# A change to a kernel

A Trainium2 kernel in raw Bass for eight cores. Each change is traced through the code before it is run; then its result is given, and at the end why.

## The inputs

The reference program's inputs, by name, type and shape, before any split over the cores:

~~~text
x: float32 [16, 128, 256]
cond_2048: float32 [16, 256]
L0_cond_Wq: float32 [128, 128]
L0_cond_Wk: float32 [128, 128]
L0_cond_Wv: float32 [128, 128]
L0_cond_b: float32 [1]
L0_attn_w_kv_down: float32 [256, 64]
L0_attn_w_kv_up_k: float32 [64, 256]
L0_attn_w_kv_up_v: float32 [64, 256]
L0_attn_w_q_down: float32 [256, 128]
L0_attn_w_q_up: float32 [128, 256]
L0_attn_w_k_rope: float32 [256, 16]
L0_attn_w_q_rope: float32 [256, 16]
L0_attn_w_out: float32 [256, 256]
L0_cond2_coupling: float32 [256, 256]
L0_cond2_bias: float32 [256]
L0_ffn_gate_w: float32 [256, 768]
L0_ffn_up_w: float32 [256, 768]
L0_ffn_down_w: float32 [768, 256]
L0_ffn_gate_scale: float32 [768]
L0_ffn_up_scale: float32 [768]
L0_ffn_down_scale: float32 [256]
L1_cond_W_ih: float32 [256, 768]
L1_cond_W_hh: float32 [256, 768]
L1_cond_b_ih: float32 [768]
L1_cond_b_hh: float32 [768]
L1_attn_qkv_w: float32 [768, 256]
L1_attn_qkv_norm_w: float32 [256]
L1_attn_proj_w: float32 [256, 256]
L1_attn_proj_norm_w: float32 [256]
L1_attn_norm_w: float32 [256]
L1_attn_s: float32 [16]
L1_ffn_w_gate_up: float32 [1408, 256]
L1_ffn_w_down: float32 [256, 704]
~~~

## The kernel

This version passes the check below. Parts that the changes do not touch are left out, as marked.

~~~python
import itertools
import math
from collections import defaultdict
from contextlib import ExitStack
import numpy as np
from concourse import mybir
F32, BF16 = mybir.dt.float32, mybir.dt.bfloat16
I32 = mybir.dt.int32
ALU = mybir.AluOpType
ACT = mybir.ActivationFunctionType
AX = mybir.AxisListType
P = 128
CORES = 8
ALL_B = 16
B, S, D = ALL_B // CORES, 128, 256
# ... lines 16 to 19 left out
def tiles_of(nc, ctx, loads):
    return {name: ctx.enter_context(nc.sbuf_tensor(name, shape, F32)) for name, shape, _ in loads}
def count_of(loads):
    return 16 * sum(len(sources) for _, _, sources in loads)
def load(sp, io, tiles, loads, done):
    for name, shape, sources in loads:
        for n, source in enumerate(sources):
            tile = tiles[name][:, n] if len(sources) > 1 else tiles[name][:]
            src = io[source] if len(io[source].shape) > 1 else io[source].partition_broadcast(P)
            sp.dma_start(tile, src).then_inc(done, 16)
def leading(tile, pattern, **sizes):
    return tile.bitcast(BF16)[:, 1::2].rearrange(pattern, **sizes)
def attention_stage(nc, io, x1, scan, ready, next_loaded, last, last_loaded):
    assert B == 2, "the batches of a core are the two halves of the free dimension"
    UNITS = 8
    HEADS = 4 * UNITS
# ... lines 36 to 38 left out
    MAX_AT = {3: (8, 9)} | {k: (k + 6,) for k in range(4, HEADS - 6)}
    STACKS = [(0, False, 0), (0, False, 1), (0, True, 0), (0, True, 1), (1, False, None), (1, True, None),
              (2, False, None), (2, True, None), (3, False, None), (3, True, None)]
    FRONT = {0: 0, 1: 7, 2: 3, 3: 5, 4: 0, 5: 7}
    STACK_AFTER = {3: 6, 5: 7, 7: 8, 9: 9}
    NEEDED = {0: 3, 1: 4, 2: 6, 3: 6, 4: 8, 5: 8, 6: 10, 7: 10}
    USERS = [user for k in range(HEADS) for user in
             [("head", k)] + ([("stack", STACK_AFTER[k])] if k in STACK_AFTER else [])]
# ... lines 47 to 57 left out
    with ExitStack() as ctx:
# ... lines 59 to 66 left out
        wv, stack_cols = first[:, 2 * P:3 * P], first[:, 3 * P:3 * P + 4]
# ... lines 68 to 72 left out
        ident_b, ident_f = last["ident"], last["ident_f"]
# ... lines 74 to 78 left out
        wvu = sb("a_wvu", [KVC, 256])
        wout = sb("a_wout", [P, 2, 256])
        wout_lead, wout_rest = (
            leading(wout[:].rearrange("p c n -> p (c n)"), "p (c n) -> p c n", c=2), sb("a_wout_rest", [P, 2, 256], BF16))
        p1 = sb("a_p1", [P, 4, 2, 256])
        k2, q2 = sb("a_k2", [P, 4, 2, P]), sb("a_q2", [P, 4, 2, P])
        stack_q, stack_k = (t[:].rearrange("p g a s -> p (g a s)").bitcast(BF16).rearrange(
            "p (g a t) -> p g a t", g=4, a=2) for t in (q2, k2))
        t16 = sb("a_t16", [2, 2, B * 256])
        t_hi = sb("a_t_hi", [2, B * 256], BF16)
        aux_rows = sb("a_aux_rows", [2, B, 256], BF16)
        x_in, x_m = sb("a_x_in", [P, 2, 256]), sb("a_x_m", [P, 2, 256])
        hi = sb("a_hi", [P, 2, 512], BF16)
        v1_hi = sb("a_v1_hi", [P, 4, H, DH1 + 1], BF16)
        v1_mid = sb("a_v1_mid", [P, 4, H, DH1 + 1], BF16)
        q_max = sb("a_q_max", [P, 2, 256], BF16)
        nm = sb("a_nm", [P, 2, 4, 2])
        mcol = sb("a_mcol", [P, 2, 2, 4, 32], BF16)
        p1_mid = sb("a_p1_mid", [P, 4, 2, 256], BF16)
        p1_hi = leading(p1[:].rearrange("p r a t -> p (r a t)"), "p (r a t) -> p r a t", r=4, a=2)
        rec = sb("a_rec", [P, 2, 2, 4])
        y = sb("a_y", [P, 2, 2, P])
        kvl, ql = sb("a_kvl", [KVC, 256]), sb("a_ql", [P, 256])
        rope_turned, rope = sb("a_rope_turned", [ROPE, 256]), sb("a_rope", [P, 2, 256])
        k2_mid, q2_mid = sb("a_k2_mid", [P, 4, 2, P], BF16), sb("a_q2_mid", [P, 4, 2, P], BF16)
        k2_hi, q2_hi = (leading(t[:].rearrange("p g a s -> p (g a s)"), "p (g a s) -> p g a s", g=4, a=2)
                        for t in (k2, q2))
        v2_hi, v2_mid = sb("a_v2_hi", [P, 2, H, DH2 + 1], BF16), sb("a_v2_mid", [P, 2, H, DH2 + 1], BF16)
        nm2 = sb("a_nm2", [P, 2, 4])
        mcol2 = sb("a_mcol2", [P, 2, 4, 32], BF16)
        max2 = sb("a_max2", [P, 2, P], BF16)
        p2, p2_mid = sb("a_p2", [P, 2, 4, P]), sb("a_p2_mid", [P, 2, 4, P], BF16)
        p2_hi = leading(p2[:].rearrange("p a g s -> p (a g s)"), "p (a g s) -> p a g s", a=2, g=4)
        rec2 = sb("a_rec2", [P, 2, 4])
        o2 = sb("a_o2", [P, 2, H, DH2])
        o2t, o2t_rest = sb("a_o2t", [P, 2, 2, P]), sb("a_o2t_rest", [P, 2, 2, P], BF16)
        o2t_lead = leading(o2t[:].rearrange("p c a n -> p (c a n)"), "p (c a n) -> p c a n", c=2, a=2)
        ps = ctx.enter_context(nc.psum_tensor("a_ps", [P, 8, 512], F32))
        v_bank, turned = ps[:, 6, :], ps[:, 3, 0:P].bitcast(BF16)
        sums = [ps[:, 0, :], ps[:, 7, :]]
        loaded, setup, consts_ready = sem("a_loaded"), sem("a_setup"), sem("a_consts_ready")
        row_loaded, first_loaded, others_loaded = sem("a_row_loaded"), sem("a_first_loaded"), sem("a_others_loaded")
        x_loaded, ident_loaded, early_loaded = sem("a_x_loaded"), sem("a_ident_loaded"), sem("a_early_loaded")
        r_c_loaded = sem("a_r_c_loaded")
        mask_loaded, x_m_ready, c_hi_ready = sem("a_mask_loaded"), sem("a_x_m_ready"), sem("a_c_hi_ready")
        halves_ready, magic_ready, rounded = sem("a_halves_ready"), sem("a_magic_ready"), sem("a_rounded")
        rests_ready, iota_ready = sem("a_rests_ready"), sem("a_iota_ready")
        lag_ready, neg_s_ready, decay_ready = sem("a_lag_ready"), sem("a_neg_s_ready"), sem("a_decay_ready")
        proj, hi_ready, mid_ready = sem("a_proj"), sem("a_hi_ready"), sem("a_mid_ready")
        v_proj, v_ready, v_hi_ready = sem("a_v_proj"), sem("a_v_ready"), sem("a_v_hi_ready")
        p1m_ready, p2m_ready, v2_hi_ready = sem("a_p1m_ready"), sem("a_p2m_ready"), sem("a_v2_hi_ready")
        q2_mid_ready, k2_mid_ready = sem("a_q2_mid_ready"), sem("a_k2_mid_ready")
        s1, max_done = sem("a_s1"), sem("a_max_done")
        mcol_hi, mcol_ready, mrow, qmax_ready = sem("a_mcol_hi"), sem("a_mcol_ready"), sem("a_mrow"), sem("a_qmax_ready")
        s2, p1_ready, p1_used = sem("a_s2"), sem("a_p1_ready"), sem("a_p1_used")
        y_ready, o2t_rest_ready, wout_rest_ready = sem("a_y_ready"), sem("a_o2t_rest_ready"), sem("a_wout_rest_ready")
        lat, lat_ready = sem("a_lat"), sem("a_lat_ready")
        rope_turned_ready, rope_done, rope_ready = sem("a_rope_turned_ready"), sem("a_rope_done"), sem("a_rope_ready")
        kq2, kq2_ready = sem("a_kq2"), sem("a_kq2_ready")
        v2p, v2_ready = sem("a_v2p"), sem("a_v2_ready")
        t1, red2_done, mcol2_hi, max2_done = sem("a_t1"), sem("a_red2_done"), sem("a_mcol2_hi"), sem("a_max2_done")
        mrow2, max2_ready = sem("a_mrow2"), sem("a_max2_ready")
        t2, p2_ready, o2_done, o2_ready = sem("a_t2"), sem("a_p2_ready"), sem("a_o2_done"), sem("a_o2_ready")
        o2t_done, o2t_ready, y2 = sem("a_o2t_done"), sem("a_o2t_ready"), sem("a_y2")
        chain, pool_chain, x1_loaded = sem("a_chain"), sem("a_pool_chain"), sem("a_x1_loaded")
        aux_ready, aux_k_ready, pick_ready, wout_loaded = sem("a_aux_ready"), sem("a_aux_k_ready"), sem("a_pick_ready"), sem("a_wout_loaded")
        SETUP, CONSTS_READY = 6, 1
        block = ctx.enter_context(nc.Block())
        CONSTS = [(pick_f, "pick"), (rope_w, "rope_w"), (turns, "turns"),
                  (spread, "spread"), (wkvd, "wkvd"), (wqd, "wqd"), (wku, "wku"), (wqu, "wqu"), (wvu, "wvu")]
        EARLY, COLUMNS, LATER = SCAN_LOADS[:1], SCAN_LOADS[1:2], SCAN_LOADS[2:]
        magic = magic_of(last)
        gru = [(scan["g_ih"], ready["ih_hi"], ready["ih_mid"]), (scan["c_w"], ready["hh_hi"], ready["hh_mid"])]
        w_f, w8 = scan["g_w_f"], ready["w8"]
        CHUNKS, CHUNK = 3, 2 * FF0 // 3
        QK_ORDER = [(0, False), (1, False), (0, True), (1, True), (2, False), (3, False), (2, True), (3, True)]
        QK_BANKS = (4, 5, 6, 7, 6, 7, 6, 7)
        def heads2(u):
            gp, rp, par = u // 4, u // 2 % 2, u % 2
            return gp, rp, par
# ... lines 159 to 168 stand in the diff
            sp.dma_start(others[:], io["others"]).then_inc(others_loaded, 16)
            load(sp, io, scan, EARLY, r_c_loaded)
            sp.dma_start(wout[:], io["wout"]).then_inc(wout_loaded, 16)
            for tile, name in CONSTS:
                sp.dma_start(tile[:], io[name]).then_inc(loaded, 16)
            load(sp, io, scan, LATER, next_loaded)
            sp.dma_start(x1[:], io["x_fsb"]).then_inc(x1_loaded, 16)
            load(sp, io, last, LAST_LOADS, last_loaded)
        @block.gpsimd
        def _(pool):
            pool.memset(v1_hi[:], 1.0).then_inc(setup, 1)
            pool.memset(mcol[:], 0.0).then_inc(setup, 1)
            pool.memset(v1_mid[:], 0.0).then_inc(setup, 1)
            pool.memset(v2_hi[:], 1.0).then_inc(setup, 1)
            pool.memset(v2_mid[:], 0.0).then_inc(setup, 1)
            pool.memset(mcol2[:], 0.0).then_inc(setup, 1)
            pool.memset(last["ones"][:], 1.0).then_inc(iota_ready, 1)
            pool.memset(last["minus_round"][:], -ROUND).then_inc(iota_ready, 1)
            pool.iota(lag[:], [[1, P]], base=0, channel_multiplier=-1,
                      allow_small_or_imprecise_dtypes=True).then_inc(iota_ready, 1)
            pool.wait_ge(row_loaded, 16)
            nc.gpsimd.tensor_copy(aux_k[:], aux_f).then_inc(aux_k_ready, 1)
            pool.wait_ge(iota_ready, 3)
            nc.gpsimd.tensor_scalar(causal[:], lag[:], 0.0, None, ALU.is_ge).then_inc(lag_ready, 1)
            pool.wait_ge(lag_ready, 1)
            nc.gpsimd.tensor_scalar(lag[:], lag[:], 0.0, None, ALU.max).then_inc(lag_ready, 1)
            pool.wait_ge(ident_loaded, 16)
            nc.gpsimd.tensor_copy(ident_b[:], ident_f[:]).then_inc(consts_ready, 1)
            linked = [0]
            def link(ins):
                linked[0] += 1
                ins.then_inc(pool_chain, 1)
                pool.wait_ge(pool_chain, linked[0])
            pool.wait_ge(early_loaded, count_of(COLUMNS))
            scan_constants(nc, scan, ready, link)
            def split_max(u):
                pool.wait_ge(max_done, 4 * u + 4)
                if u >= 2:
                    pool.wait_ge(mrow, u - 1)
                cols = mcol[:, u % 2, :, :, :]
                negated = nm[:, u % 2, :, :].rearrange("p j a -> p a j")
                nc.gpsimd.tensor_copy(cols[:, :, :, 26], negated).then_inc(mcol_hi, 1)
                pool.wait_ge(mcol_hi, u + 1)
                nc.gpsimd.tensor_tensor(cols[:, :, :, 27], negated, cols[:, :, :, 26],
                                        ALU.subtract).then_inc(mcol_ready, 1)
            def p1_rest(k):
                pool.wait_ge(p1_ready, k + 1)
                if k >= 4:
                    pool.wait_ge(p1_used, k - 3)
                nc.gpsimd.tensor_tensor(p1_mid[:, k % 4], p1[:, k % 4], p1_hi[:, k % 4],
                                        ALU.subtract).then_inc(p1m_ready, 1)
            def scan_weights(n):
                cols = slice(n % CHUNKS * CHUNK, (n % CHUNKS + 1) * CHUNK)
                flat = "p c n -> p (c n)"
                if n < 2 * CHUNKS:
                    w, gru_hi, gru_mid = gru[n // CHUNKS]
                    pool.wait_ge(halves_ready, n // CHUNKS + 1)
                    part = nc.gpsimd.tensor_tensor(gru_mid[:].rearrange(flat)[:, cols], w[:].rearrange(flat)[:, cols],
                                                   gru_hi[:].rearrange(flat)[:, cols], ALU.subtract)
                elif n < 3 * CHUNKS:
                    pool.wait_ge(magic_ready, 1)
                    part = nc.gpsimd.tensor_tensor(w_f[:, 0, cols], w_f[:, 0, cols], magic[:, 0, cols], ALU.add)
                else:
                    pool.wait_ge(rests_ready, n - CHUNKS + 1)
                    part = nc.gpsimd.tensor_tensor(w8[:, 0, cols], w_f[:, 0, cols], magic[:, 0, cols], ALU.subtract)
                part.then_inc(rests_ready, 1)
            pool.wait_ge(setup, SETUP)
            split_max(0)
            c_f, c_hi, c_mid = scan["r_c"], ready["c_hi"], ready["c_mid"]
            pool.wait_ge(c_hi_ready, 1)
            nc.gpsimd.tensor_tensor(c_mid[:], c_f[:], c_hi[:], ALU.subtract).then_inc(c_hi_ready, 1)
            for k in range(HEADS):
                p1_rest(k)
                if k % 4 == 0 and k // 4 + 1 < UNITS:
                    split_max(k // 4 + 1)
            pool.wait_ge(wout_loaded, 16)
            nc.gpsimd.tensor_tensor(wout_rest[:], wout[:], wout_lead, ALU.subtract).then_inc(wout_rest_ready, 1)
            for n in range(2 * CHUNKS):
                scan_weights(n)
            def k2_rest(g):
                pool.wait_ge(kq2_ready, QK_ORDER.index((g, True)) + 1)
                nc.gpsimd.tensor_tensor(k2_mid[:, g], k2[:, g], k2_hi[:, g], ALU.subtract).then_inc(k2_mid_ready, 1)
            def split_max2(u):
                gp, rp, par = heads2(u)
                pool.wait_ge(red2_done, u + 1)
                if u >= 2:
                    pool.wait_ge(mrow2, u - 1)
                cols = mcol2[:, par, 2 * rp:2 * rp + 2, 4 * gp:4 * gp + 4].rearrange("p j (g two) -> p j g two", two=2)
                negated = nm2[:, par, :].rearrange("p (j g) -> p j g", j=2)
                nc.gpsimd.tensor_copy(cols[:, :, :, 0], negated).then_inc(mcol2_hi, 1)
                pool.wait_ge(mcol2_hi, u + 1)
                nc.gpsimd.tensor_tensor(cols[:, :, :, 1], negated, cols[:, :, :, 0],
                                        ALU.subtract).then_inc(max2_done, 1)
            k2_rest(0)
            k2_rest(1)
            split_max2(0)
            beside = iter(range(2 * CHUNKS, 4 * CHUNKS))
            scan_weights(next(beside))
            split_max2(1)
            k2_rest(2)
            k2_rest(3)
            split_max2(2)
            for u in range(UNITS):
                pool.wait_ge(p2_ready, u + 1)
                if u >= 2:
                    pool.wait_ge(o2_done, u - 1)
                nc.gpsimd.tensor_tensor(p2_mid[:, u % 2], p2[:, u % 2], p2_hi[:, u % 2],
                                        ALU.subtract).then_inc(p2m_ready, 1)
                if u + 3 < UNITS:
                    split_max2(u + 3)
                if u in (2, 4, 5):
                    scan_weights(next(beside))
            for n in beside:
                scan_weights(n)
        @block.tensor
        def _(pe):
            pe.wait_ge(setup, 1)
            warm = v1_hi[:].rearrange("p m h d -> p (m h d)")
# ... lines 287 to 292 stand in the diff
                w = w_stack[is_k][0] if g == 0 else w_stack[is_k][1][:, g - 1, :]
                if is_k:
                    nc.tensor.matmul(out, w, x_m[:, batches, :], start=True, stop=False)
                    mm = nc.tensor.matmul(out, aux_k[:], aux_rows[:, batches, :], start=False, stop=True)
                else:
                    mm = nc.tensor.matmul(out, w, x_in[:, batches, :], start=True, stop=True)
                mm.then_inc(proj, 1)
            def bank_released(user):
                at = place_of[user] - 3
                if at < 0:
                    return
                kind, n = USERS[at]
                if kind == "head":
# ... lines 306 to 315 stand in the diff
                                          stack_q[rows, u // 2, u % 2, qt * P:(qt + 1) * P],
                                          stack_k[rows, u // 2, u % 2, :], start=True, stop=True)
                mm.then_inc(s1, 1)
            def max_rows(u):
                pe.wait_ge(mcol_ready, u + 1)
                if u >= 1:
                    pe.wait_ge(qmax_ready, u)
                for qt in range(2):
                    mm = nc.tensor.transpose(turned[:, qt * P:(qt + 1) * P],
                                             mcol[:, u % 2, qt, :, :], ident_b[:])
                mm.then_inc(mrow, 1)
            def scores_for_exp(k):
                u, j = k // 4, k % 4
                if j == 0:
                    pe.wait_ge(qmax_ready, u + 1)
                bank_released(("head", k))
                rows = slice(32 * j, 32 * j + 32)
                for kc in range(2):
                    mm = nc.tensor.matmul(ps[:, bank_of(("head", k)), kc * 256:(kc + 1) * 256],
                                          stack_k[rows, u // 2, u % 2, kc * P:(kc + 1) * P],
                                          q_max[rows, u % 2, :], start=True, stop=True)
                mm.then_inc(s2, 1)
            def values(k):
                u, j = k // 4, k % 4
                g, par = u // 2, u % 2
                if j == 0 and u >= 2:
                    pe.wait_ge(y_ready, u - 1)
                pe.wait_ge(p1m_ready, k + 1)
                terms = ((p1_hi, v1_hi), (p1_hi, v1_mid), (p1_mid, v1_hi))
                for qt in range(2):
                    at = (qt * 4 + j) * (DH1 + 1)
                    for kc in range(2):
                        for n, (pr, v) in enumerate(terms):
                            mm = nc.tensor.matmul(sums[u % 2][:, at:at + DH1 + 1],
                                                  pr[:, k % 4, kc, qt * P:(qt + 1) * P],
# ... lines 351 to 382 stand in the diff
            scores_for_exp(1)
# ... lines 384 to 389 stand in the diff
            scores_for_max(7)
            for k in range(3, HEADS):
                if k % 4 == 3 and k // 4 + 1 < UNITS:
                    max_rows(k // 4 + 1)
                scores_for_exp(k)
# ... lines 395 to 407 stand in the diff
                                          start=kc == 0, stop=kc == 1)
                return mm
            pe.wait_ge(loaded, 16 * len(CONSTS))
            pe.wait_ge(max_done, HEADS)
            pe.wait_ge(qmax_ready, UNITS)
            pe.wait_ge(y_ready, UNITS - 1)
            over_time(1, ROPE, rope_w, 0)
            for k in range(HEADS - LAG, HEADS):
                values(k)
            over_time(2, KVC, wkvd, 0)
            pe.wait_ge(y_ready, UNITS)
            over_time(1, ROPE, rope_w, 1).then_inc(lat, 1)
            over_time(2, KVC, wkvd, 1).then_inc(lat, 1)
            over_time(3, P, wqd, 0)
            over_time(3, P, wqd, 1).then_inc(lat, 1)
            pe.wait_ge(rope_turned_ready, 1)
            for is_k in range(2):
                mm = nc.tensor.matmul(ps[:, 0, is_k * 256:(is_k + 1) * 256], spread[:, is_k, :], rope_turned[:],
                                      start=True, stop=True)
            mm.then_inc(rope_done, 1)
            def queries_keys(n):
                g, is_k = QK_ORDER[n]
                if n >= 4:
                    pe.wait_ge(kq2_ready, n - 1)
                if is_k:
                    mm = nc.tensor.matmul(ps[:, QK_BANKS[n], 0:256], wku[:, g, :], kvl[:], start=True, stop=True)
                else:
                    mm = nc.tensor.matmul(ps[:, QK_BANKS[n], 0:256], wqu[:, g, :], ql[:], start=True, stop=True)
                mm.then_inc(kq2, 1)
            def scores2_for_max(u):
                gp, rp, par = heads2(u)
                if u >= 1:
                    pe.wait_ge(red2_done, u)
                for g in (2 * gp, 2 * gp + 1):
                    for j in (2 * rp, 2 * rp + 1):
                        rows = slice(32 * j, 32 * j + 32)
                        mm = nc.tensor.matmul(ps[:, j % 2, g % 2 * P:(g % 2 + 1) * P], q2_hi[rows, g, par, :],
                                              k2_hi[rows, g, par, :], start=True, stop=True)
                mm.then_inc(t1, 1)
            def max_rows2(u):
                pe.wait_ge(max2_done, u + 1)
                if u >= 1:
                    pe.wait_ge(max2_ready, u)
                nc.tensor.transpose(turned[:, 0:P], mcol2[:, u % 2, :, :], ident_b[:]).then_inc(mrow2, 1)
            def scores2_for_exp(u):
                gp, rp, par = heads2(u)
                pe.wait_ge(max2_ready, u + 1)
                if u == 0:
                    pe.wait_ge(pick_ready, 1)
                if u % 4 == 0:
                    pe.wait_ge(q2_mid_ready, 2 * gp + 2)
                    pe.wait_ge(k2_mid_ready, 2 * gp + 2)
                if u == 1:
                    pe.wait_ge(kq2_ready, 8)
                if u >= 2:
                    pe.wait_ge(p2_ready, u - 1)
                for g in (2 * gp, 2 * gp + 1):
                    for n, (kk, qq) in enumerate(((k2_hi, q2_hi), (k2_hi, q2_mid), (k2_mid, q2_hi), (None, None))):
                        for j in (2 * rp, 2 * rp + 1):
                            rows = slice(32 * j, 32 * j + 32)
                            out = ps[:, 4 + 2 * (u % 2) + j % 2, g % 2 * P:(g % 2 + 1) * P]
                            if n < 3:
                                nc.tensor.matmul(out, kk[rows, g, par, :], qq[rows, g, par, :], start=n == 0, stop=False)
                            else:
                                mm = nc.tensor.matmul(out, pick_b[rows, g, :], max2[rows, par, :], start=False, stop=True)
                mm.then_inc(t2, 1)
            def values2(u):
                gp, rp, par = heads2(u)
                pe.wait_ge(p2m_ready, u + 1)
                if u == 0:
                    pe.wait_ge(v2_ready, 1)
                if u >= 1:
                    pe.wait_ge(o2_ready, u)
                for i in range(4):
                    at = i * (DH2 + 1)
                    head = 4 * (2 * gp + i % 2) + 2 * rp + i // 2
                    for n, (pr, v) in enumerate(((p2_hi, v2_hi), (p2_hi, v2_mid), (p2_mid, v2_hi))):
                        mm = nc.tensor.matmul(ps[:, 2, at:at + DH2 + 1], pr[:, par, i, :],
                                              v[:, par, head, :], start=n == 0, stop=n == 2)
                mm.then_inc(o2_done, 1)
# ... lines 488 to 550 left out
        def _(act):
            act.dma_start(rows[:], io["rows"]).then_inc(row_loaded, 16)
            act.dma_start(first[:], io["first"]).then_inc(first_loaded, 16)
            act.preload_act_table(ACT.Exp)
            act.wait_ge(first_loaded, 16)
            def stack_hi(n):
                act.wait_ge(proj, n + 1)
                if n >= 2:
                    act.wait_ge(mid_ready, n - 1)
# ... lines 560 to 565 left out
            act.wait_ge(v_proj, 2)
            nc.scalar.activation(v1_hi[:, :, :, 0:DH1], v_bank.rearrange("p (m h d) -> p m h d", m=4, d=DH1),
# ... lines 568 to 571 left out
            for k in range(HEADS):
# ... lines 573 to 579 left out
                if k in STACK_AFTER:
                    stack_hi(STACK_AFTER[k])
# ... lines 582 to 585 left out
            for w, gru_hi, _ in gru:
# ... lines 587 to 619 left out
        def _(dve):
# ... lines 621 to 630 left out
            dve.wait_ge(x_loaded, 16)
            dve.wait_ge(mask_loaded, 16)
            for par in range(2):
                nc.vector.scalar_tensor_tensor(out=x_m[:, par, :], in0=x_in[:, par, :], scalar=inv_root,
# ... lines 635 to 641 left out
            def row_max(k):
# ... lines 643 to 646 left out
                nc.vector.tensor_reduce(nm[:, u % 2, j, :], ps[:, 1 + k % 2, :].rearrange("p (a t) -> p a t", a=2),
                                        AX.X, ALU.max, negate=True).then_inc(max_done, 1)
# ... lines 649 to 654 left out
            def normalise(u):
# ... lines 656 to 659 left out
                nc.vector.tensor_tensor(
                    y[:, :, par, 32 * g:32 * g + 32].rearrange("p a (j d) -> p a j d", j=4), o[:, :, :, 0:DH1],
                    rec[:, u % 2, :, :].unsqueeze(3).broadcast_to([P, 2, 4, DH1]), ALU.mult).then_inc(y_ready, 1)
            def stack_mid(n):
                g, is_k, _ = STACKS[n]
# ... lines 665 to 667 left out
                nc.vector.scalar_tensor_tensor(out=stack[:, g, batches_of(n)].rearrange("p a t -> p (a t)"),
                                               in0=hi[:, n % 2, cols], scalar=mid, in1=ps[:, bank_of(("stack", n)), cols],
                                               op0=ALU.mult, op1=ALU.add).then_inc(mid_ready, 1)
            dve.wait_ge(first_loaded, 16)
# ... lines 672 to 679 left out
            nc.vector.tensor_tensor(v1_mid[:, :, :, 0:DH1], v_bank.rearrange("p (m h d) -> p m h d", m=4, d=DH1),
# ... lines 681 to 687 left out
            for k in range(3, HEADS):
                if k % 4 == 3 and k // 4 + 1 < UNITS:
                    add_max(k // 4 + 1)
                if k - 1 in STACK_AFTER:
                    stack_mid(STACK_AFTER[k - 1])
# ... lines 693 to 706 left out
            for _ in float8_magic(0):
# ... lines 708 to 728 left out
            def normalise2(u):
# ... lines 730 to 733 left out
                out = nc.vector.tensor_tensor(
                    o2[:, par, 8 * gp:8 * gp + 8, :].rearrange("p (g j) d -> p j g d", g=2)[:, 2 * rp:2 * rp + 2],
                    o[:, :, 0:DH2].rearrange("p (j g) d -> p j g d", j=2),
                    rec2[:, u % 2, :].rearrange("p (j g) -> p j g", j=2).unsqueeze(3).broadcast_to([P, 2, 2, DH2]),
# ... lines 738 to 796 left out
LAST_BANK = 1
# ... lines 798 to 813 left out
def last_tiles_of(nc, ctx):
# ... lines 815 to 818 left out
    for name, (shape, dt) in shapes.items():
        last[name] = ctx.enter_context(nc.sbuf_tensor("l_" + name, shape, dt))
# ... lines 821 to 823 left out
    last["block"] = ctx.enter_context(nc.sbuf_tensor("l_block", [P, sum(words.values())], F32))
# ... lines 825 to 921 left out
def scan_stage(nc, x1, hidden, tiles, ready, last, layers):
# ... lines 923 to 942 left out
    with ExitStack() as ctx:
# ... lines 944 to 976 left out
        ps = ctx.enter_context(nc.psum_tensor("s_ps", [P, 8, 512], F32))
# ... lines 978 to 983 left out
        def gates_of(bank, tile):
            return ps[:, bank + tile % 2, 0:4 * N].rearrange("p (c s b) -> p c s b", c=4, b=B)
        prep, drive_ready = sem("s_prep"), sem("s_drive_ready")
        coef_ready, float8_done = sem("s_coef_ready"), sem("g_float8_done")
        tanh_ready, sq_ready, mid_ready = sem("r_tanh_ready"), sem("r_sq_ready"), sem("r_mid_ready")
# ... lines 989 to 1065 left out
        def _(sp):
            for half in range(2):
                layers["sync"](sp, half)
        @block.gpsimd
        def _(pool):
            TS, TT = nc.gpsimd.tensor_scalar, nc.gpsimd.tensor_tensor
            def osc(t, i):
                h_i = rec[:, row(t), q_at(i) + 1, :].unsqueeze(1).broadcast_to([P, 2, W])
# ... lines 1074 to 1080 left out
                if i == 0:
# ... lines 1082 to 1084 left out
                    q_pair = rec[:, row(t), q_at(0), :].unsqueeze(1).broadcast_to([P, 2, W])
# ... lines 1086 to 1122 left out
        def _(act):
# ... lines 1124 to 1133 left out
            def last_weights(step):
# ... lines 1135 to 1170 left out
                if 0 <= n < len(BLOCKS):
# ... lines 1172 to 1176 left out
                    if w is qkv and at < 2 * D:
                        block_in = block_in.rearrange("p (h d) -> p h d", d=DH2).unsqueeze(2).broadcast_to([P, H // 2, 2, DH2])
# ... lines 1179 to 1204 left out
        def _(pe):
            def fill(group):
# ... lines 1207 to 1211 left out
                for n, d in enumerate((drive_hi, drive_mid, drive_lo)):
                    nc.tensor.matmul(ps[:, FIELD_BANK, at:at + 4 * W * FILL_STEPS], ident[:],
                                     d[:, steps, :].unsqueeze(2).broadcast_to([P, FILL_STEPS, 4, W]),
                                     start=n == 0, stop=n == 2, skip_group_check=True)
            def osc(t, i):
# ... lines 1217 to 1227 left out
                pe.wait_ge(mid_ready, 4 * t + i + 1)
# ... lines 1229 to 1261 left out
            def last_weights(step):
                pieces = [(ROUND1 + 1 + r, r, range(2), D) for r in range(R1)]
                pieces += [(ROUND2 + 1 + n, R1 + n, range((width + P - 1) // P), width)
                           for n, (_, _, width) in enumerate(PIECES)]
# ... lines 1266 to 1280 left out
                if 0 <= row < R1 + R2:
# ... lines 1282 to 1284 left out
                    for part in range(3):
                        mm = nc.tensor.matmul(last_bank[:, row % 4 * P:(row % 4 + 1) * P],
                                              scale_parts[:, part, row:row + 1].broadcast_to([P, P]), ident[:],
# ... lines 1288 to 1320 left out
            def inputs(tile):
                if tile > 1:
                    pe.wait_ge(h_ready, (tile - 1) * TILE)
                for bank, at in ((RZ_BANK, 0), (N_BANK, 4)):
                    for part in range(3):
                        nc.tensor.matmul(gates_of(bank, tile).rearrange("p c s b -> p c (s b)"), ident[:],
                                         b_parts[:, part, at:at + 4].unsqueeze(2).broadcast_to([P, 4, N]),
# ... lines 1328 to 1339 left out
            def gated(tile, at):
# ... lines 1341 to 1346 left out
                for _ in range(matmuls):
# ... lines 1348 to 1355 left out
        def _(dve):
# ... lines 1357 to 1387 left out
            def tanh_rest(t, i):
                dve.wait_ge(tanh_ready, 4 * t + i + 1)
                TT(th_mid[:].rearrange("p (c b) -> p c b", c=2), th[:].rearrange("p (c b) -> p c b", c=2), th_hi,
                   ALU.subtract).then_inc(mid_ready, 1)
# ... lines 1392 to 1446 left out
            def per_feature(scales, width):
                return scales.unsqueeze(2).broadcast_to([P, width, N])
# ... lines 1449 to 1472 left out
            def last_weights(step):
# ... lines 1474 to 1477 left out
                def phase(first, count):
                    return step - first if first <= step < first + count else None
# ... lines 1480 to 1521 left out
                if (n := phase(DECAY, H // 2)) is not None:
                    heads = last["decay"][:, 2 * n:2 * n + 2]
                    ins = TT(heads, heads, last["causal"][:].unsqueeze(1).broadcast_to([P, 2, P]), M)
# ... lines 1525 to 1583 left out
def last_layers(nc, ctx, x2, hidden, x3, last, out, stored):
    T, N = HALF_STEPS, HALF_STEPS * B
    UNITS, DEPTH = 4 * B, 4
# ... lines 1587 to 1647 left out
    BESIDE = {"sizes": (LAST_BANK, 0), "o": (LAST_BANK, 256), "proj": (LAST_BANK, 256)}
    ALONE = {"sizes": 7, "qk": 0, "v": 4, "scores": 0, "o": 6, "y": 4, "proj": 5, "x3": 7, "conv": 6, "xq": 4,
             "gate_up": 0, "hq": 5, "down": 0}
    def place(ps, half, name, n=0):
        bank, at = BESIDE.get(name, (LAST_BANK, 0)) if half == 0 else (ALONE[name] + n, 0)
        return ps[:, bank, at:]
# ... lines 1654 to 2088 left out
    def sync(sp, half):
        sp.wait_ge(o_ready, half + 1)
        for b in range(B):
            sp.dma_start(out[b, steps(half), :], o[b * T:(b + 1) * T, half, :]).then_inc(stored, 16)
        if half == 1:
            sp.wait_ge(stored, 2 * B * 16)
# ... lines 2095 to 2117 left out
def _arrays(v, all_cond):
# ... lines 2119 to 2130 left out
    a["rows"] = np.concatenate([np.broadcast_to(v["cond_2048"].reshape(1, -1), (2, B * 256)), aux_k.reshape(2, P),
                                less_hi, np.broadcast_to(v["L0_cond_b"].reshape(1, 1), (2, 1))], 1)
# ... lines 2133 to 2192 left out
    for core in range(CORES):
# ... lines 2194 to 2204 left out
~~~

## The check

Each version is built for the chip and then run in the instruction-level simulator with its race detector on. The run must end, and the outputs must be finite and agree with the reference within bounds. A version can fail by a data race, a semaphore race, a deadlock, NaN or inf, wrong values, a read of memory that it has not written, or a refusal by the build. The simulator fills memory that was never written with NaN and refuses most reads of bytes that still belong to an earlier tile.

## Change 1, to the kernel above

~~~diff
--- before.py
+++ after.py
@@ -159,10 +159,10 @@
         @block.sync
         def _(sp):
             sp.dma_start(x_in[:], io["x_cbt"]).then_inc(x_loaded, 16)
+            sp.wait_ge(x_loaded, 16)
+            sp.wait_ge(first_loaded, 16)
             sp.dma_start(mask_s[:].rearrange("p b s -> p (b s)"), io["cond_row"].partition_broadcast(P))\
                 .then_inc(mask_loaded, 16)
-            sp.wait_ge(x_loaded, 16)
-            sp.wait_ge(first_loaded, 16)
             sp.wait_ge(mask_loaded, 16)
             sp.dma_start(ident_f[:], io["ident_f"]).then_inc(ident_loaded, 16)
             load(sp, io, scan, COLUMNS, early_loaded)
@@ -287,6 +287,10 @@
             def keep_busy(bank, count):
                 for _ in range(count):
                     nc.tensor.matmul(ps[:, bank, :], warm[:, 0:P], warm[:, 0:512], start=True, stop=True)
+            def keep_clock(bank, count):
+                for _ in range(count):
+                    nc.tensor.matmul(ps[:, bank, :], ident_b[:], ident_b[:].unsqueeze(1).broadcast_to([P, 4, P]),
+                                     start=True, stop=True)
             def stack(n):
                 g, is_k, _ = STACKS[n]
                 out, batches = ps[:, bank_of(("stack", n)), columns_of(n)], batches_of(n)
@@ -306,10 +310,11 @@
                     pe.wait_ge(p1_ready, n + 1)
                 else:
                     pe.wait_ge(mid_ready, n + 1)
-            def scores_for_max(k):
+            def scores_for_max(k, fillers=0):
                 u, j = k // 4, k % 4
                 if k >= 2:
                     pe.wait_ge(max_done, k - 1)
+                keep_clock(1 + k % 2, fillers)
                 rows = slice(32 * j, 32 * j + 32)
                 for qt in range(2):
                     mm = nc.tensor.matmul(ps[:, 1 + k % 2, qt * 256:(qt + 1) * 256],
@@ -351,32 +356,34 @@
                                                   v[:, 2 * par + kc, 4 * g + j, :], start=kc == 0 and n == 0,
                                                   stop=kc == 1 and n == len(terms) - 1)
                 mm.then_inc(p1_used, 1)
-            keep_busy(1, 6)
+            keep_busy(1, 9)
             pe.wait_ge(x_loaded, 16)
             pe.wait_ge(first_loaded, 16)
             stack(0)
             stack(1)
+            def value_projection(ms):
+                for m in ms:
+                    mm = nc.tensor.matmul(v_bank[:, m * P:(m + 1) * P], x_in[:, m // 2, (m % 2) * P:(m % 2 + 1) * P],
+                                          wv, start=True, stop=True)
+                mm.then_inc(v_proj, 1)
+            value_projection((0, 1))
+            value_projection((2, 3))
             pe.wait_ge(aux_k_ready, 1)
             pe.wait_ge(aux_ready, 4)
             pe.wait_ge(x_m_ready, 1)
             stack(2)
             pe.wait_ge(x_m_ready, 2)
             stack(3)
-            def value_projection(ms):
-                for m in ms:
-                    mm = nc.tensor.matmul(v_bank[:, m * P:(m + 1) * P], x_in[:, m // 2, (m % 2) * P:(m % 2 + 1) * P],
-                                          wv, start=True, stop=True)
-                mm.then_inc(v_proj, 1)
             pe.wait_ge(mid_ready, NEEDED[0])
             scores_for_max(0)
             scores_for_max(1)
-            value_projection((0, 1))
             scores_for_max(2)
-            value_projection((2, 3))
             scores_for_max(3)
             pe.wait_ge(others_loaded, 16)
             stack(4)
             pe.wait_ge(consts_ready, CONSTS_READY)
+            pe.wait_ge(max_done, 4)
+            keep_clock(1, 2)
             max_rows(0)
             scores_for_exp(0)
             pe.wait_ge(mid_ready, NEEDED[1])
@@ -384,6 +391,8 @@
             scores_for_max(4)
             scores_for_max(5)
             stack(5)
+            pe.wait_ge(max_done, 6)
+            keep_clock(1, 1)
             pe.wait_ge(v_ready, 1)
             scores_for_exp(2)
             scores_for_max(6)
@@ -395,13 +404,16 @@
                 for n in MAX_AT.get(k, ()):
                     if n % 4 == 0:
                         pe.wait_ge(mid_ready, NEEDED[n // 4])
-                    scores_for_max(n)
+                    scores_for_max(n, 0 if k in STACK_AFTER else 1 if k <= max(STACK_AFTER) else 1 + k % 2)
                 if k in STACK_AFTER:
                     bank_released(("stack", STACK_AFTER[k]))
                     stack(STACK_AFTER[k])
                 if k == LAG:
                     pe.wait_ge(mid_ready, 5)
                 values(k - LAG)
+                if k >= HEADS - 5:
+                    pe.wait_ge(max_done, HEADS)
+                    keep_clock(1, 1 + k % 2)
             def over_time(at, out, w, par):
                 for kc in range(2):
                     mm = nc.tensor.matmul(ps[0:out, at, par * P:(par + 1) * P], w[:, kc], y[:, kc, par, :],
~~~

### Trace

1. Hunks in order.
 - Sync queue: the `mask_s` load (`mask_loaded`) moves behind `sp.wait_ge(x_loaded, 16)` and `sp.wait_ge(first_loaded, 16)`.
 - New `keep_clock(bank, count)`: matmuls of `ident_b` into a whole PSUM bank.
 - `scores_for_max(k, fillers=0)`: `keep_clock(1 + k % 2, fillers)` after the `max_done` wait; banks 1 and 2.
 - Front of the tensor queue: `keep_busy(1, 9)` instead of 6; `value_projection` moves ahead of stack(2) (bank 6, `v_proj`); `pe.wait_ge(max_done, 4)` and `keep_clock(1, 2)` before `max_rows(0)`.
 - After stack(5): `pe.wait_ge(max_done, 6)` and `keep_clock(1, 1)`.
 - Main loop: fillers for the later maxima; for k of 27 to 31, `pe.wait_ge(max_done, HEADS)` and `keep_clock(1, 1 + k % 2)`.

2. Sync queue. Can the two waits now stall the mask? `x_loaded` comes from the DMA issued just before. `first_loaded` comes from `act.dma_start(first[:], ...)`, the second instruction of the scalar queue, with no wait in front of it. Both therefore arrive without the mask. The vector queue waits for `x_loaded` and then `mask_loaded`, so it only starts `x_m` later. The wait `sp.wait_ge(mask_loaded, 16)` still precedes the `ident_f` load. Each semaphore has one DMA to reach 16, so no other increment can meet these waits.

3. Operands of `keep_clock`. The output is `ps[:, bank, :]`, [128, 512] fp32, exactly one 2 KiB bank. The stationary operand is `ident_b[:]`, [128, 128]. The moving operand is [128, 4, 128] with a zero step, 512 columns, the limit the Trainium skill gives in its TensorE page. Can a flat output meet a three-dimensional moving operand? `fill` in `scan_stage` does so: a flat `ps[:, FIELD_BANK, ...]` against `d[...].unsqueeze(2).broadcast_to([P, FILL_STEPS, 4, W])`. Both operands are the same tile, so their dtypes cannot differ. The partition step is dim 0 alone; the broadcast lies in the free dimension.

4. Who writes `ident_b` before the first filler? The gpsimd line `nc.gpsimd.tensor_copy(ident_b[:], ident_f[:]).then_inc(consts_ready, 1)` does. The tensor queue meets `pe.wait_ge(consts_ready, CONSTS_READY)` before `keep_clock(1, 2)`. The earlier calls `scores_for_max(0)` to `(3)` use `fillers=0`, so they issue nothing. Thus no unwritten byte is read.

5. `keep_busy(1, 9)` reads `v1_hi` as `warm`. The scalar engine overwrites `v1_hi[:, :, :, 0:DH1]` after `act.wait_ge(v_proj, 2)`. With the projection moved up, can that write overtake the fillers' reads? `v_proj` is raised on a matmul issued after all nine. The TensorE page states that matmuls complete in program order, so at `v_proj` = 2 all the reads are finished. Bank 1 is next written by `scores_for_max(0)` on the same queue.

6. `value_projection` earlier. It reads `x_in` and `wv`, a slice of `first`; `pe.wait_ge(x_loaded, 16)` and `pe.wait_ge(first_loaded, 16)` stand above it. It writes bank 6. `FRONT` gives stacks 0 to 3 the values 0, 7, 3, 5, which read as banks; `bank_of` itself is left out. No printed access touches bank 6 earlier, and the next writer is held by `pe.wait_ge(v_ready, 1)` before `scores_for_exp(2)`. Each call raises `v_proj` once, so the total is still 2.

7. Did the old position carry an order that someone needed? Formerly `v_proj` followed `pe.wait_ge(aux_k_ready, 1)`, which sits behind all the gpsimd memsets. The vector write of `v1_mid[..., 0:DH1]` must follow `memset(v1_mid)`. The lines just before it (672 to 679) are left out, so its own waits are not visible. The stacks' middle parts still need stack(2) and stack(3), both behind `aux_k_ready`. For `v1_hi` the route is closed: `pe.wait_ge(setup, 1)` precedes the tensor work, and that memset is the first to raise `setup`. Nothing printed shows a lost order.

8. `pe.wait_ge(max_done, 4)`. Row maxima 0 to 3 are needed, and `scores_for_max(0)` to `(3)` have been issued. Could this block? The next call, `max_rows(0)`, already waits for `mcol_ready` ≥ 1, which gpsimd produces only after `pool.wait_ge(max_done, 4 * u + 4)` = 4. The new wait asks for nothing the passing order did not need there. Bank 1 held heads 0 and 2, both read by then, so the filler meets no vector read of the bank.

9. `pe.wait_ge(max_done, 6)` stands after heads 4 and 5 and stack(5). Bank 1 last held head 4, read at count 5. Can row maximum 5 depend on something issued later? The old queue already required 6 at `scores_for_max(7)`, with only `scores_for_exp(2)` and `scores_for_max(6)` in between. A block would need the vector queue to place row maximum 5 behind something that depends on `scores_for_exp(2)` or `scores_for_max(6)`. The vector order in lines 681 to 687 and the scalar lines placing `stack_hi(5)` are left out, so this stays open but unsupported; heads 4, 5 and stack(5) are all already issued.

10. Fillers in `scores_for_max`. For k = 10 the loop is at trip 4: 4 is not in `STACK_AFTER` and 4 <= 9, so one filler goes to bank 1, after `max_done` ≥ 9, meaning head 8, the bank's previous holder, is read. For trip 25, n = 31: 1 + 1 = 2 fillers in bank 2 after `max_done` ≥ 30, meaning head 29 is read. At trips 3, 5, 7, 9 there are none. The real scores follow with `start=True` and overwrite all 512 columns; `s1` is on the last of them, so no reader sees the identity. The filler and a K = 32 score matmul share a bank: is that the row-tile collision of the PSUM page? The filler occupies all four row groups, so it is not a second row tile beside the score's; `keep_busy(1, ...)` followed by `scores_for_max(0)` has the same shape.

11. The tail, k = 27 to 31. Does `max_done` ≥ 32 arrive by trip 27? Head 31's scores are issued at trip 25. At trip 27, `27 % 4 == 3` and 27 // 4 + 1 = 7 < 8, so `max_rows(7)` runs first and waits for `mcol_ready` ≥ 8, which needs `max_done` ≥ 32. The new wait is therefore already met. From then on no row maximum of these heads reads bank 1. `over_time(1, ...)` writes it later on the same queue with `start=kc == 0`, which clears the filler's bits on the quadrants it writes.

12. Weighing. No certain fault was found. The riskiest new access is the filler write into bank 1 or 2, a bank the vector engine reads; `pe.wait_ge(max_done, k - 1)` closes it in `scores_for_max`, and the explicit waits for 4, 6 and `HEADS` close it elsewhere. The remaining doubts are a deadlock at the wait for 6 and, less, the order of the `v1_mid` memset, both resting on unseen lines. The forecast is that the version should pass.

Verdict before the run: it passes the check (chance of passing: 88 in 100).

### Result

The version passed the check.

## Why change 1 passed

A near version failed with a data race:

~~~text
PsumBankConflict: PSUM bank conflict (core 0): DVE READ(a_ps) and the earlier PE WRITE(a_ps) both use PSUM bank 3, partitions 0-31, and nothing orders them: the earlier instruction is PE instruction #214 and engine DVE is only synchronized with PE instructions through #196.
Prior Instruction I-628 :  PE Matmult out=[dt.float32@a_ps_set+1664:[[4096, 128], [1, 384]]] in=[dt.bfloat16@l_ident_set:[[128, 128], [0, 3], [1, 128]], dt.bfloat16@l_ident_set:[[128, 128], [1, 128]]] start_tensor_calc=True stop_tensor_calc=True tile_size=(128, 128) tile_position=(0, 0) 
[cut]
~~~

From that version to this one (the hunks that bear on the fault; 2 others are left out):

~~~diff
--- before.py
+++ after.py
@@ -288,7 +288,7 @@
                 for _ in range(count):
                     nc.tensor.matmul(ps[:, bank, :], warm[:, 0:P], warm[:, 0:512], start=True, stop=True)
-            def keep_clock(count):
+            def keep_clock(bank, count):
                 for _ in range(count):
-                    nc.tensor.matmul(ps[:, 3, P:4 * P], ident_b[:], ident_b[:].unsqueeze(1).broadcast_to([P, 3, P]),
+                    nc.tensor.matmul(ps[:, bank, :], ident_b[:], ident_b[:].unsqueeze(1).broadcast_to([P, 4, P]),
                                      start=True, stop=True)
             def stack(n):
@@ -311,8 +311,9 @@
                 else:
                     pe.wait_ge(mid_ready, n + 1)
-            def scores_for_max(k):
+            def scores_for_max(k, fillers=0):
                 u, j = k // 4, k % 4
                 if k >= 2:
                     pe.wait_ge(max_done, k - 1)
+                keep_clock(1 + k % 2, fillers)
                 rows = slice(32 * j, 32 * j + 32)
                 for qt in range(2):
@@ -403,5 +405,5 @@
                     if n % 4 == 0:
                         pe.wait_ge(mid_ready, NEEDED[n // 4])
-                    scores_for_max(n)
+                    scores_for_max(n, 0 if k in STACK_AFTER else 1 if k <= max(STACK_AFTER) else 1 + k % 2)
                 if k in STACK_AFTER:
                     bank_released(("stack", STACK_AFTER[k]))
@@ -410,5 +412,7 @@
                     pe.wait_ge(mid_ready, 5)
                 values(k - LAG)
-                keep_clock(0 if k in STACK_AFTER else 1 if k <= max(STACK_AFTER) else 2)
+                if k >= HEADS - 5:
+                    pe.wait_ge(max_done, HEADS)
+                    keep_clock(1, 1 + k % 2)
             def over_time(at, out, w, par):
                 for kc in range(2):
~~~

The weakest place is a filler writing a PSUM bank that the vector engine reads. The PSUM page forbids two engines on one bank × quadrant at the same time, whatever the columns. In this version the filler goes to bank `1 + k % 2`, behind `pe.wait_ge(max_done, k - 1)`. That wait proves that `tensor_reduce` has finished with the head that last held the bank. In the last trips `pe.wait_ge(max_done, HEADS)` does the same.

The near version wrote `ps[:, 3, P:4 * P]`: offset 1664 = 3 × 512 + 128, 384 columns, as in the message. `turned` is columns 0 to P of that bank, so disjoint columns did not help. Its main-loop fillers stood after `values(k - LAG)` with no wait of their own for the reader of `turned`.

Trip 11 fits the message. After the second transpose of `max_rows(3)` come 2 matmuls of `scores_for_exp(11)`, 2 of `scores_for_max(17)`, 12 of `values` and 2 fillers, which is 18 = 214 − 196. The `qmax_ready` wait comes only at head 12. The vector read is therefore likely the one that makes `q_max`; its line is not printed.

On a chip. No chip run of this version is shown, and a pass in the simulator leaves that open.

The trace in hindsight. The forecast was right. Step 10 decided it, with steps 8 and 11: each filler was tied to the `max_done` count of its bank's previous head, and the counts 9, 30 and 32 recompute.

Step 9 is false in "with only `scores_for_exp(2)` and `scores_for_max(6)` in between": `pe.wait_ge(v_ready, 1)` stood there too. Its question about row maximum 5 is settled in the simulator by the pass, as is step 7's about the order of the `v1_mid` memset. Steps 6, 7 and 9 rested partly on left-out lines: `bank_of` and the vector and scalar orders. The trace did not note that these fillers stay out of bank 3, where `turned` lies.

To carry over. When filler matmuls are added to keep the tensor engine busy, check for every trip that all other engines' earlier reads and writes of the whole target bank are waited for before the filler, and that their later ones are ordered behind it; unused columns of a shared bank give no protection.
